# A change to a kernel

A Trainium2 kernel in raw Bass. Each change is traced through the code before it is run; then its result is given, and at the end why.

## The inputs

The reference program's inputs, by name, type and shape:

~~~text
x: float32 [12500, 64]
src: int32 [212500]
dst: int32 [212500]
edge_attr_16: float32 [212500, 16]
L0_gnn_enc_W: float32 [64, 64]
L0_gnn_enc_b: float32 [64]
L0_gnn_msg_W1: float32 [3, 144, 64]
L0_gnn_msg_b1: float32 [3, 64]
L0_gnn_msg_W2: float32 [3, 64, 64]
L0_gnn_msg_b2: float32 [3, 64]
L0_gnn_gru_Wih: float32 [3, 64, 192]
L0_gnn_gru_Whh: float32 [3, 64, 192]
L0_gnn_gru_bih: float32 [3, 192]
L0_gnn_gru_bhh: float32 [3, 192]
L0_gnn_ro_W1: float32 [64, 64]
L0_gnn_ro_b1: float32 [64]
L0_gnn_ro_W2: float32 [64, 64]
L0_gnn_ro_b2: float32 [64]
~~~

## The kernel

This version passes the check below. Parts that the changes do not touch are left out, as marked.

~~~python
import concourse.bass as bass
from concourse import mybir
from contextlib import ExitStack
F32 = mybir.dt.float32
BF16 = mybir.dt.bfloat16
I32 = mybir.dt.int32
U32 = mybir.dt.uint32
ALU = mybir.AluOpType
ACT = mybir.ActivationFunctionType
AX = mybir.AxisListType
LAYERS = 3
HID = 64
EDGE_DIM = 16
NODES = 12500
EDGES = 212500
EDGE_TILES = 8
STEP = EDGE_TILES * 128
STEPS = -(-EDGES // STEP)
WINDOW = 96
FEATS = WINDOW + EDGE_DIM
KEDGE = FEATS + 1
LOOP_STEPS = 8
LOOPS = STEPS // LOOP_STEPS
CHUNK = 468
CPART = CHUNK // 4
CHUNKS = -(-NODES // CHUNK)
LOOPED = CHUNKS - 1
HALF = LOOP_STEPS // 2
NPAD = CHUNKS * CHUNK
NWIN = NPAD + WINDOW
MAX_PASSES = NODES // WINDOW + 1
LAST_PART = (NODES - (CHUNKS - 1) * CHUNK) // 4
GATHER_SLOTS = 4
CREDIT = GATHER_SLOTS
PAIRS = CHUNKS // 2
X_PIECES = [(0, 2), (2, 10), (10, CHUNKS)]
assert CHUNKS == 2 * PAIRS + 1 and LOOPED == LOOPS
GRU_OPS = 6
NORM_OPS = 9
EPS = 1e-5
def build(nc, io):
    with ExitStack() as ctx:
        def sb(name, shape, dt=F32):
            return ctx.enter_context(nc.sbuf_tensor(name, shape, dt))
        def sem(name):
            return ctx.enter_context(nc.semaphore(name))
        p_tab = [nc.dram_tensor(f"p_tab{l}", [NPAD, HID], F32).ap() for l in range(LAYERS)]
        q_tab = [nc.dram_tensor(f"q_tab{l}", [NWIN, HID], F32).ap() for l in range(LAYERS)]
        range_tab = nc.dram_tensor("range_tab", [2, STEPS], F32).ap()
        ident = sb("ident", [128, 128], BF16)
        zeros = sb("zeros", [128, CHUNK])
        iota_i = sb("iota_i", [128, WINDOW], I32)
        stair_i = sb("stair_i", [1, STEPS], I32)
        stair = sb("stair", [1, STEPS])
        rungs_i = sb("rungs_i", [1, MAX_PASSES], I32)
        rungs = sb("rungs", [1, MAX_PASSES])
        enc_w = sb("enc_w", [HID, 2 * HID])
        enc_b = sb("enc_b", [128, 1])
        w1_nodes = sb("w1_nodes", [128, LAYERS, 2 * HID])
        w2t_b2 = sb("w2t_b2", [HID, LAYERS, HID + 1])
        wih = sb("wih", [HID, LAYERS, 3 * HID])
        gate_w = sb("gate_w", [128, LAYERS, 4 * HID])
# ... lines 63 to 73 left out
        rel = sb("rel", [128, STEPS, EDGE_TILES])
# ... lines 75 to 86 left out
        state = sb("state", [128, NWIN])
# ... lines 88 to 93 left out
        pick = [sb(f"pick{s}", [128, STEP]) for s in range(2)]
        source = sb("source", [128, LAYERS, 2, HID])
        pre = [sb(f"pre{s}", [128, EDGE_TILES, HID]) for s in range(2)]
        msg = [sb(f"msg{s}", [128, EDGE_TILES, HID + 1]) for s in range(2)]
        h_enc = [sb(f"h_enc{s}", [128, CHUNK]) for s in range(2)]
        chunk = sb("chunk", [128, CHUNK])
        chunk_deg = sb("chunk_deg", [128, CHUNK])
        zr = sb("zr", [128, CHUNK])
# ... lines 102 to 108 left out
        hid = sb("hid", [HID + 1, CHUNK])
# ... lines 110 to 120 left out
        bank = [ctx.enter_context(nc.psum_tensor(f"bank{i}", [128, 512], F32)) for i in range(5)]
        iota_ps = bank[0][:, 0:WINDOW]
        sum_ps = bank[1]
        zr_ps, n_ps, pq_ps = bank[2], bank[3], bank[4]
        hott_ps = ctx.enter_context(nc.psum_tensor("hott_ps", [128, STEP], BF16))
        pre_ps = [ctx.enter_context(nc.psum_tensor(f"pre_ps{s}", [128, EDGE_TILES, HID], F32)) for s in range(2)]
# ... lines 127 to 129 left out
        weights_in = sem("weights_in")
# ... lines 131 to 136 left out
        zero_rows = sem("zero_rows")
        zeroed = sem("zeroed")
        cleared = sem("cleared")
        sums_clear = sem("sums_clear")
        bias_ready = sem("bias_ready")
        x_in = [sem(f"x_in{q}") for q in range(len(X_PIECES))]
        enc_in = sem("enc_in")
        enc_ps = sem("enc_ps")
        enc_h = sem("enc_h")
        enc_kept = sem("enc_kept")
        enc_projected = sem("enc_projected")
        enc_staged = sem("enc_staged")
        stored = [sem(f"stored{s}") for s in range(2)]
# ... lines 150 to 153 left out
        hot_t_ready = sem("hot_t_ready")
        hot_ready = sem("hot_ready")
        flipped = sem("flipped")
        pick_ready = sem("pick_ready")
        combined = sem("combined")
        added = sem("added")
        msg_ready = sem("msg_ready")
        scattered = sem("scattered")
        summed = sem("summed")
        windows = sem("windows")
        window_step = sem("window_step")
        pass_read = sem("pass_read")
        chunk_in = sem("chunk_in")
        gates_ps = sem("gates_ps")
        zr_ready = sem("zr_ready")
        gru = sem("gru")
        n_ready = sem("n_ready")
# ... lines 171 to 179 left out
        out_done = sem("out_done")
        def done(k):
            return k + (CREDIT + 1)
        def slot_free(k, slots=2):
            return k + (CREDIT + 1 - slots)
        def single_free(k):
            return k + CREDIT
        def arrivals(k, s, each, slots=2):
            return (k - s) * (each // slots) + each
        def cols(c):
            return bass.ds(c * CHUNK, CHUNK)
        def before(l, c):
            return c + l * CHUNKS
# ... lines 193 to 197 left out
        def settle(eng):
            eng.sem_inc(pace, 1)
        def load_flags(eng):
            eng.wait_ge(windows, 1)
            return (eng.value_load(flags[0:1, 0:1], min_val=1, max_val=MAX_PASSES),
                    eng.value_load(flags[0:1, 1:2], min_val=0, max_val=STEPS + MAX_PASSES))
        def run_layer(eng, l, passes, slow, lead=None, front=None, back=None, trail=None, chunk_stage=None, end_pass=None,
                      end_passes=None):
            k0 = 0 if l == 0 else passes * (l * STEPS)
            last = k0 + passes * STEPS - 1
            def part(what, i, k, g, j):
                if what:
                    n = i * LOOP_STEPS + j
                    what(l, n, k + n, g + n, j % GATHER_SLOTS)
            def round_of_steps(i, k, g, with_chunks, first=False, final=False):
                for j in range(LOOP_STEPS):
                    if j + 2 < LOOP_STEPS or not final:
                        part(lead, i, k, g, j + 2)
                    if j + 1 < LOOP_STEPS or not final:
                        part(front, i, k, g, j + 1)
                    if j or not first:
                        part(trail, i, k, g, j - 1)
                    part(back, i, k, g, j)
                    if with_chunks and chunk_stage:
                        if not final:
                            chunk_stage(l, j, i - 1, k + i * LOOP_STEPS - 1)
                        else:
                            half = j // HALF
                            for stage_n in range(2 * (j % HALF), 2 * (j % HALF) + 2):
                                chunk_stage(l, stage_n, i - 1 + half, k + i * LOOP_STEPS + half * HALF - 1)
            def one_pass(k, g, with_chunks):
                part(lead, 0, k, g, 0)
                part(lead, 0, k, g, 1)
                part(front, 0, k, g, 0)
                round_of_steps(0, k, g, False, first=True)
                with eng.Fori(1, LOOPS - 1) as i:
                    round_of_steps(i, k, g, with_chunks)
                round_of_steps(LOOPS - 1, k, g, with_chunks, final=True)
                part(trail, LOOPS - 1, k, g, LOOP_STEPS - 1)
            with eng.If(slow == 0):
                one_pass(k0, l * STEPS, True)
            with eng.Else():
                with eng.Fori(0, passes) as w:
                    one_pass(k0 + w * STEPS, 0, False)
                    if end_pass:
                        end_pass(l, w, k0 + w * STEPS + (STEPS - 1))
                if end_passes:
                    end_passes(l)
                if chunk_stage:
                    with eng.Fori(0, LOOPED) as c:
                        for j in range(LOOP_STEPS):
                            chunk_stage(l, j, c, last)
            if chunk_stage:
                for j in range(LOOP_STEPS):
                    chunk_stage(l, j, LOOPED, last)
        def chunk_rows(table, c):
            rows = table.rearrange("(c p j) f -> c p j f", p=CPART, j=4)
            return rows[bass.ds(c, 1)].rearrange("o p j f -> (o p) j f")
        enc_h_ps = [zr_ps, n_ps]
        enc_pq_ps = [pq_ps, sum_ps]
        def pq_view(ps):
            return ps[0:CPART, :].rearrange("p (j t f) -> p j t f", j=4, t=2)
        block = ctx.enter_context(nc.Block())
        @block.sync
        def _(sp):
            for t in range(2):
                sp.dma_start(enc_w[:, t * HID:(t + 1) * HID], io["enc_W"]).then_inc(enc_in, 16)
            sp.dma_start(enc_b[HID:128, :], io["enc_b"]).then_inc(enc_in, 16)
            sp.dma_start(w1_nodes[HID:128], io["w1_nodes"]).then_inc(enc_in, 16)
            for q, (first, end) in enumerate(X_PIECES):
                piece = slice(first * CHUNK, end * CHUNK)
                sp.dma_start(state[0:HID, piece], io["x_t"][:, piece]).then_inc(x_in[q], 16)
                if q == 0:
                    sp.dma_start(dst_steps, io["dst_steps"]).then_inc(steps_in, 16)
            sp.dma_start(dst_i[:], io["dst"]).then_inc(dst_in, 16)
            def enc_store(c, s):
                sp.wait_ge(enc_staged, done(c))
                settle(sp)
                sp.dma_start(chunk_rows(p_tab[0], c), stage[s][:, 0]).then_inc(stored[s], 16)
                sp.dma_start(chunk_rows(q_tab[0][0:NPAD, :], c), stage[s][:, 1]).then_inc(stored[s], 16)
            with sp.Fori(0, PAIRS) as i:
                for s in range(2):
                    enc_store(i * 2 + s, s)
            enc_store(CHUNKS - 1, 0)
            sp.wait_ge(zeroed, 1)
            for l in range(LAYERS):
                sp.dma_start(q_tab[l][NPAD:NWIN, :], zeros[0:WINDOW, 0:HID]).then_inc(zero_rows, 16)
            passes, slow = load_flags(sp)
            def lead(l, m, k, g, s):
                sp.wait_ge(added, slot_free(k, GATHER_SLOTS))
                settle(sp)
                sp.dma_start(idx[s][:], io["src"][bass.ds(m, 1)].rearrange("o p g -> (o p) g")).then_inc(idx_in[s], 16)
            def front(l, m, k, g, s):
                s = s % 2
                if isinstance(m, int) and m == 0:
                    all_stored(sp, l)
                sp.wait_ge(combined, slot_free(k))
                settle(sp)
                sp.dma_start(pick[s][WINDOW:FEATS, :], io["edge_t"][bass.ds(m, 1)].rearrange("o d e -> (o d) e")).then_inc(edge_in[s], 16)
                base = sp.value_load(base_i[0:1, bass.ds(m, 1)], min_val=0, max_val=NODES)
                sp.dma_start(source[0:WINDOW, l, s, :], q_tab[l][bass.ds(base, WINDOW), :]).then_inc(edge_in[s], 16)
            def end_pass(l, w, k):
                sp.sem_inc(pass_read, 1)
                sp.wait_ge(windows, (passes + 1) * l + w + 2)
                settle(sp)
            def end_passes(l):
                sp.wait_ge(windows, (passes + 1) * (l + 1) + 1)
                settle(sp)
            def chunk_stage(l, j, c, last):
                if l == LAYERS - 1 and j == 2:
                    sp.wait_ge(norm, c * NORM_OPS + 1)
                    settle(sp)
                    sp.dma_start(x_rows[:], chunk_rows(io["x_pad"], c)).then_inc(xr_in, 16)
            sp.wait_ge(cleared, 1)
            sp.wait_ge(zero_rows, 16 * LAYERS)
            for l in range(LAYERS):
                run_layer(sp, l, passes, slow, lead, front, None, None, chunk_stage, end_pass, end_passes)
        @block.gpsimd
        def _(pool):
            nc.gpsimd.memset(ident[:], 1.0).then_inc(consts, 1)
            nc.gpsimd.iota(iota_i[:], pattern=[[1, WINDOW]], base=0, channel_multiplier=0)
            final = (LOOPS - 1) * LOOP_STEPS
            nc.gpsimd.iota(stair_i[:, 0:final], pattern=[[CHUNK, LOOPS - 1], [0, LOOP_STEPS]], base=0, channel_multiplier=0)
            nc.gpsimd.iota(stair_i[:, final:STEPS], pattern=[[CHUNK, 2], [0, HALF]], base=(LOOPS - 1) * CHUNK,
                           channel_multiplier=0)
            nc.gpsimd.iota(rungs_i[:], pattern=[[WINDOW, MAX_PASSES]], base=0, channel_multiplier=0)
            pool.wait_ge(consts, 1)
            nc.gpsimd.affine_select(out=ident[:], in_=ident[:], compare_op=ALU.is_equal, fill=0.0, base=0,
                                    pattern=[[-1, 128]], channel_multiplier=1).then_inc(consts, 1)
            pool.dma_start(w2t_b2[:], io["w2t_b2"]).then_inc(weights_in, 16)
            pool.dma_start(wih[:], io["wih"]).then_inc(weights_in, 16)
            pool.dma_start(bias_zr[:], io["bih"][0:128, :]).then_inc(weights_in, 16)
            pool.dma_start(bias_hzr[:], io["bhh"][0:128, :]).then_inc(weights_in, 16)
            pool.dma_start(bias_in[:], io["bih"][128:192, :]).then_inc(weights_in, 16)
            pool.dma_start(bias_hn[HID:128, :], io["bhh"][128:192, :]).then_inc(weights_in, 16)
            pool.wait_ge(reduced, 1)
            with nc.allow_non_contiguous_dma(reason="two numbers for each partition, once"):
                for k in range(2):
                    pool.dma_start(range_tab[k:k + 1, :].rearrange("o (p j) -> (o p) j", j=2),
                                   low_high[:, k, :]).then_inc(range_out, 16)
            pool.dma_start(ro_w1[HID:128, :], io["ro_W1"]).then_inc(weights_in, 16)
            pool.dma_start(ro_b1[:], io["ro_b1"]).then_inc(weights_in, 16)
            pool.wait_ge(range_out, 32)
            pool.dma_start(base_all[:], range_tab[0:1, :].to_broadcast([128, STEPS])).then_inc(range_in, 16)
            pool.dma_start(base_f[:], range_tab[0:1, :]).then_inc(range_in, 16)
            pool.dma_start(high_f[:], range_tab[1:2, :]).then_inc(range_in, 16)
            pool.dma_start(ro_w2b[:], io["ro_w2b"]).then_inc(weights_in, 16)
            for s in range(2):
                pool.dma_start(source[WINDOW:KEDGE, :, s, :], io["w1_edge"]).then_inc(weights_in, 16)
            pool.wait_ge(setup, 1)
            pool.dma_start(gate_w[HID:128, :, 0:2 * HID], io["whh"][:, :, 0:2 * HID]).then_inc(weights_in, 16)
            pool.dma_start(gate_w[HID:128, :, 3 * HID:4 * HID], io["whh"][:, :, 2 * HID:3 * HID]).then_inc(weights_in, 16)
            pool.wait_ge(consts, 2)
            nc.gpsimd.memset(state[0:HID, NPAD:NWIN], 0.0).then_inc(sums_clear, 1)
            pool.wait_ge(sums_clear, 1)
            nc.gpsimd.memset(degree[HID:HID + 1, :], 0.0).then_inc(sums_clear, 1)
            passes, slow = load_flags(pool)
            def lead(l, m, k, g, s):
                pool.wait_ge(idx_in[s], arrivals(k, s, 16, GATHER_SLOTS))
                pool.wait_ge(added, slot_free(k, GATHER_SLOTS))
                settle(pool)
                for g in range(EDGE_TILES):
                    pool.indirect_dma_start(
                        out=p_src[s][:, g, :], out_offset=None, in_=p_tab[l],
                        in_offset=bass.IndirectOffsetOnAxis(ap=idx[s][:, g:g + 1], axis=0)).then_inc(gathered[s], 16)
            def end_pass(l, w, k):
                pool.wait_ge(added, done(k))
                settle(pool)
                pool.inc_swdge_sem(gathered, [16 * EDGE_TILES * STEPS // GATHER_SLOTS] * GATHER_SLOTS, mode="sub")
                pool.sem_inc(pass_read, 1)
            for l in range(LAYERS):
                all_stored(pool, l)
                run_layer(pool, l, passes, slow, lead, end_pass=end_pass)
        @block.tensor
        def _(pe):
            pe.sem_inc(enc_ps, CREDIT)
            pe.sem_inc(enc_projected, CREDIT)
            pe.sem_inc(flipped, CREDIT)
            pe.sem_inc(combined, CREDIT)
            pe.sem_inc(scattered, CREDIT)
            pe.sem_inc(projected, 1)
            pe.sem_inc(hid_ps, 1)
            def enc_hidden(c, s):
                pe.wait_ge(enc_h, slot_free(c))
                settle(pe)
                nc.tensor.matmul(enc_h_ps[s][:, 0:CHUNK], enc_w[:], state[0:HID, cols(c)], start=True, stop=True).then_inc(enc_ps, 1)
            def enc_project(c, s):
                pe.wait_ge(enc_h, done(c))
                pe.wait_ge(enc_staged, slot_free(c))
                hn = h_enc[s][:].rearrange("q (p j) -> q j p", j=4)
                for j in range(4):
                    last = nc.tensor.matmul(enc_pq_ps[s][0:CPART, j * 128:(j + 1) * 128], hn[HID:128, j, :],
                                            w1_nodes[HID:128, 0, :], start=True, stop=True)
                last.then_inc(enc_projected, 1)
            pe.wait_ge(enc_in, 64)
            for q, (first, end) in enumerate(X_PIECES):
                pe.wait_ge(x_in[q], 16)
                if q == 0:
                    enc_hidden(0, 0)
                    enc_hidden(1, 1)
                else:
                    with pe.Fori(first // 2, end // 2) as i:
                        for s in range(2):
                            enc_project(i * 2 + (s - 2), s)
                            enc_hidden(i * 2 + s, s)
            enc_project(CHUNKS - 3, 0)
            enc_hidden(CHUNKS - 1, 0)
            enc_project(CHUNKS - 2, 1)
            enc_project(CHUNKS - 1, 0)
            pe.wait_ge(weights_in, 16 * 13)
            for l in range(LAYERS):
                pe.wait_ge(enc_h, done(CHUNKS - 1))
                if l:
                    pe.wait_ge(vw_sb, l)
                nc.tensor.matmul(zr_ps[0:HID + 1, 0:3 * HID], w2t_b2[:, l, :], wih[:, l, :], start=True, stop=True).then_inc(vw_ps, 1)
            pe.wait_ge(vw_sb, LAYERS)
            pe.wait_ge(cleared, 1)
            pe.wait_ge(consts, 2)
            pe.wait_ge(enc_staged, done(CHUNKS - 1))
            passes, slow = load_flags(pe)
            def lead(l, m, k, g, s):
                s = s % 2
                pe.wait_ge(hot_t_ready, done(k))
                pe.wait_ge(pick_ready, single_free(k))
                for g in range(EDGE_TILES):
                    last = nc.tensor.transpose(hott_ps[0:WINDOW, g * 128:(g + 1) * 128], hot_t[s][:, g, :], ident[:])
                last.then_inc(flipped, 1)
            def front(l, m, k, g, s):
                s = s % 2
                pe.wait_ge(pick_ready, done(k))
                pe.wait_ge(edge_in[s], arrivals(k, s, 32))
                pe.wait_ge(added, slot_free(k))
                for g in range(EDGE_TILES):
                    last = nc.tensor.matmul(pre_ps[s][:, g, :], pick[s][0:KEDGE, g * 128:(g + 1) * 128],
                                            source[0:KEDGE, l, s, :], start=True, stop=True)
                last.then_inc(combined, 1)
            def back(l, m, k, g, s):
                s = s % 2
                pe.wait_ge(hot_ready, done(k))
                pe.wait_ge(msg_ready, done(k))
                pe.wait_ge(summed, single_free(k))
                for g in range(EDGE_TILES):
                    last = nc.tensor.matmul(sum_ps[0:HID + 1, 0:WINDOW], msg[s][:, g, :], hot[s][:, g, :],
                                            start=(g == 0), stop=(g == EDGE_TILES - 1))
                last.then_inc(scattered, 1)
            def chunk_stage(l, j, c, last):
                n = before(l, c)
                if j == 0:
                    pe.wait_ge(chunk_in, n + 1)
                    if l == LAYERS - 1:
                        pe.wait_ge(hid_ready, c + 1)
                    for ps, g in ((zr_ps, 0), (n_ps, 2 * HID)):
                        nc.tensor.matmul(ps[:, 0:CHUNK], gate_w[:, l, g:g + 128], chunk[:], start=True, stop=False)
                        end = nc.tensor.matmul(ps[:, 0:CHUNK], deg_w[HID:HID + 1, l, g:g + 128],
                                               chunk_deg[HID:HID + 1, :], start=False, stop=True)
                    end.then_inc(gates_ps, 1)
                if j == 3:
                    pe.wait_ge(gru, GRU_OPS * (n + 1) + 1)
                    if l < LAYERS - 1:
                        pe.wait_ge(staged, n + 1)
                        hn = h_next[:].rearrange("q (p j) -> q j p", j=4)
                        for q in range(4):
                            end = nc.tensor.matmul(pq_ps[0:CPART, q * 128:(q + 1) * 128], hn[HID:128, q, :],
                                                   w1_nodes[HID:128, l + 1, :], start=True, stop=True)
                        end.then_inc(projected, 1)
                    else:
                        settle(pe)
                        nc.tensor.matmul(zr_ps[0:HID, 0:CHUNK], ro_w1[HID:128, :], h_next[HID:128, :],
                                         start=True, stop=True).then_inc(hid_ps, 1)
                if j == 4 and l == LAYERS - 1:
                    pe.wait_ge(hid_ready, c + 2)
                    pe.wait_ge(norm, c * NORM_OPS + 1)
                    hv = hid[:].rearrange("q (p j) -> q j p", j=4)
                    for q in range(4):
                        end = nc.tensor.matmul(pq_ps[0:CPART, q * HID:(q + 1) * HID], hv[:, q, :], ro_w2b[:],
                                               start=True, stop=True)
                    end.then_inc(y_ps, 1)
            for l in range(LAYERS):
                if l == LAYERS - 1:
                    pe.wait_ge(staged, CHUNKS * l + 1)
                run_layer(pe, l, passes, slow, lead, front, back, None, chunk_stage)
        @block.scalar
        def _(act):
            for credit in (enc_kept, enc_staged):
                act.sem_inc(credit, CREDIT)
            def enc_chunk(c, s, n_stored):
                act.wait_ge(enc_h, done(c))
                nc.scalar.copy(state[HID:128, cols(c)], h_enc[s][HID:128, :]).then_inc(enc_kept, 1)
                act.wait_ge(enc_projected, done(c))
                if n_stored is not None:
                    act.wait_ge(stored[s], n_stored)
                nc.scalar.copy(stage[s][:].rearrange("p t j f -> p j t f"), pq_view(enc_pq_ps[s])).then_inc(enc_staged, 1)
            for c in range(2):
                enc_chunk(c, c, None)
# ... lines 492 to 496 left out
            for l in range(LAYERS):
                act.wait_ge(vw_ps, l + 1)
                nc.scalar.copy(gate_w[0:HID, l, 0:3 * HID], zr_ps[0:HID, 0:3 * HID])
                nc.scalar.copy(deg_w[HID:HID + 1, l, 0:3 * HID], zr_ps[HID:HID + 1, 0:3 * HID]).then_inc(vw_sb, 1)
            passes, slow = load_flags(act)
            act.wait_ge(cleared, 1)
            act.wait_ge(bias_ready, 1)
            for credit in (pick_ready, msg_ready):
                act.sem_inc(credit, CREDIT)
            for credit in (staged, h_kept, hid_ready):
                act.sem_inc(credit, 1)
            act.sem_inc(out_done, 16)
            act.wait_ge(enc_kept, done(CHUNKS - 1))
            def lead(l, m, k, g, s):
                s = s % 2
                act.wait_ge(flipped, done(k))
                act.wait_ge(combined, slot_free(k))
                nc.scalar.copy(pick[s][0:WINDOW, :], hott_ps[0:WINDOW, :]).then_inc(pick_ready, 1)
            def back(l, m, k, g, s):
                s = s % 2
                act.wait_ge(added, done(k))
                act.wait_ge(scattered, slot_free(k))
                nc.scalar.activation(msg[s][:, :, 0:HID], pre[s][:], ACT.Relu).then_inc(msg_ready, 1)
            def chunk_stage(l, j, c, last):
                n = before(l, c)
                if j == 0:
                    act.wait_ge(summed, done(last))
                    act.wait_ge(gru, n * GRU_OPS + 1)
                    if l:
                        act.wait_ge(h_kept, CHUNKS * l + 1)
                    nc.scalar.copy(chunk[:], state[:, cols(c)])
                    nc.scalar.copy(chunk_deg[HID:HID + 1, :], degree[HID:HID + 1, cols(c)]).then_inc(chunk_in, 1)
                if j == 1:
                    act.wait_ge(gates_ps, n + 1)
                    nc.scalar.activation(zr[:], zr_ps[:, 0:CHUNK], ACT.Sigmoid, bias=bias_zr[:, l:l + 1]).then_inc(zr_ready, 1)
                if j == 2:
                    act.wait_ge(gru, GRU_OPS * n + 4)
                    nc.scalar.activation(n_hi[HID:128, :], npre[:], ACT.Tanh, bias=bias_in[:, l:l + 1]).then_inc(n_ready, 1)
                if j == 3 and l < LAYERS - 1:
                    act.wait_ge(gru, GRU_OPS * (n + 1) + 1)
                    nc.scalar.copy(state[HID:128, cols(c)], h_next[HID:128, :]).then_inc(h_kept, 1)
                if j == 4 and l < LAYERS - 1:
                    act.wait_ge(projected, n + 2)
                    act.wait_ge(stored[0], stored_before(l, c))
                    nc.scalar.copy(stage[0][:].rearrange("p t j f -> p j t f"), pq_view(pq_ps)).then_inc(staged, 1)
                    act.wait_ge(staged, n + 2)
                    act.dma_start(chunk_rows(p_tab[l + 1], c), stage[0][:, 0]).then_inc(stored[0], 16)
                    act.dma_start(chunk_rows(q_tab[l + 1][0:NPAD, :], c), stage[0][:, 1]).then_inc(stored[0], 16)
                if j == 4 and l == LAYERS - 1:
                    act.wait_ge(hid_ps, c + 2)
                    act.wait_ge(norm, c * NORM_OPS + 1)
                    nc.scalar.activation(hid[0:HID, :], zr_ps[0:HID, 0:CHUNK], ACT.Relu, bias=ro_b1[:]).then_inc(hid_ready, 1)
                if j == 6 and l == LAYERS - 1:
                    act.wait_ge(norm, c * NORM_OPS + 8)
                    nc.scalar.activation(sd[:], veps[:], ACT.Sqrt).then_inc(sd_ready, 1)
                if j == 7 and l == LAYERS - 1:
                    act.wait_ge(norm, (c + 1) * NORM_OPS + 1)
                    if isinstance(c, int) and c == CHUNKS - 1:
                        act.dma_start(io["out"][c * CHUNK:NODES, :].rearrange("(p j) f -> p j f", j=4),
                                      y_out[0:LAST_PART]).then_inc(out_done, 16)
                    else:
                        act.dma_start(chunk_rows(io["out"][0:(CHUNKS - 1) * CHUNK, :], c), y_out[:]).then_inc(out_done, 16)
            for l in range(LAYERS):
                run_layer(act, l, passes, slow, lead, None, back, None, chunk_stage)
            act.wait_ge(out_done, 16 * (CHUNKS + 1))
        @block.vector
        def _(dve):
            for credit in (enc_h, hot_t_ready, hot_ready, added, summed):
                dve.sem_inc(credit, CREDIT)
            dve.sem_inc(gru, 1)
            dve.sem_inc(norm, 1)
            nc.vector.memset(zeros[:], 0.0).then_inc(zeroed, 1)
            nc.vector.memset(gate_w[:], 0.0)
            nc.vector.memset(deg_w[:], 0.0).then_inc(setup, 1)
            dve.wait_ge(enc_in, 64)
            dve.wait_ge(zeroed, 1)
            def enc_chunk(c, s):
                dve.wait_ge(enc_ps, done(c))
                dve.wait_ge(enc_kept, slot_free(c))
                dve.wait_ge(enc_projected, slot_free(c))
                nc.vector.tensor_scalar(h_enc[s][HID:128, :], enc_h_ps[s][HID:128, 0:CHUNK], enc_b[HID:128, :],
                                        None, ALU.add).then_inc(enc_h, 1)
                nc.vector.tensor_copy(state[0:HID, cols(c)], zeros[0:HID, :]).then_inc(sums_clear, 1)
            for c in range(2):
                enc_chunk(c, c)
            dve.wait_ge(steps_in, 16)
            nc.vector.tensor_reduce(low_high[:, 0, :], dst_steps, AX.X, ALU.min)
            nc.vector.tensor_reduce(low_high[:, 1, :], dst_steps, AX.X, ALU.max).then_inc(reduced, 1)
            with dve.Fori(1, 5) as i:
                for s in range(2):
                    enc_chunk(i * 2 + s, s)
            chain = [1]
            def link(op):
                chain[0] += 1
                op.then_inc(setup, 1)
                dve.wait_ge(setup, chain[0])
# ... lines 593 to 606 left out
            link(nc.vector.scalar_tensor_tensor(slow_f[:], passes_f[:], -1.0, late_n[:], ALU.add, ALU.add))
            nc.vector.tensor_copy(flags[0:1, 0:1], passes_f[:])
            nc.vector.tensor_copy(flags[0:1, 1:2], slow_f[:]).then_inc(windows, 1)
            with dve.Fori(5, PAIRS) as i:
                for s in range(2):
                    enc_chunk(i * 2 + s, s)
            enc_chunk(CHUNKS - 1, 0)
            nc.vector.tensor_tensor(rel[:], dst_i[:], base_all[:].unsqueeze(2).to_broadcast([128, STEPS, EDGE_TILES]), ALU.subtract)
            nc.vector.memset(hid[HID:HID + 1, :], 1.0)
            for s in range(2):
                nc.vector.memset(pick[s][WINDOW:128, :], 1.0)
                last = nc.vector.memset(msg[s][:], 1.0)
            last.then_inc(cleared, 1)
            dve.wait_ge(weights_in, 16 * 13)
            nc.vector.tensor_tensor(bias_zr[:], bias_zr[:], bias_hzr[:], ALU.add).then_inc(bias_ready, 1)
            dve.wait_ge(sums_clear, 2 + CHUNKS)
            dve.wait_ge(cleared, 1)
            passes, slow = load_flags(dve)
            def rel_of(m):
                return rel[:, bass.ds(m, 1), :].rearrange("p o g -> p (o g)").unsqueeze(2).to_broadcast([128, EDGE_TILES, WINDOW])
            node = iota_ps.unsqueeze(1).to_broadcast([128, EDGE_TILES, WINDOW])
            def lead(l, m, k, g, s):
                s = s % 2
                dve.wait_ge(flipped, slot_free(k))
                nc.vector.tensor_tensor(hot_t[s][:], rel_of(m), node, ALU.is_equal).then_inc(hot_t_ready, 1)
            def front(l, m, k, g, s):
                s = s % 2
                dve.wait_ge(scattered, slot_free(k))
                nc.vector.tensor_tensor(hot[s][:], rel_of(m), node, ALU.is_equal).then_inc(hot_ready, 1)
            def back(l, m, k, g, s):
                r, s = s, s % 2
                dve.wait_ge(gathered[r], arrivals(g, r, 16 * EDGE_TILES, GATHER_SLOTS))
                dve.wait_ge(combined, done(k))
                dve.wait_ge(msg_ready, slot_free(k))
                nc.vector.tensor_tensor(pre[s][:], pre_ps[s][:], p_src[r][:], ALU.add).then_inc(added, 1)
            def trail(l, m, k, g, s):
                base = dve.value_load(base_i[0:1, bass.ds(m, 1)], min_val=0, max_val=NODES)
                dve.wait_ge(scattered, done(k))
                dve.wait_ge(summed, single_free(k))
                here = bass.ds(base, WINDOW)
                nc.vector.tensor_tensor(state[0:HID, here], sum_ps[0:HID, 0:WINDOW], state[0:HID, here], ALU.add)
                nc.vector.tensor_tensor(degree[HID:HID + 1, here], sum_ps[HID:HID + 1, 0:WINDOW],
                                        degree[HID:HID + 1, here], ALU.add).then_inc(summed, 1)
            def end_pass(l, w, k):
                dve.wait_ge(hot_ready, done(k))
                dve.wait_ge(pass_read, (passes * l + w + 1) * 2)
                nc.vector.tensor_scalar(rel[:], rel[:], float(-WINDOW), None, ALU.add)
                nc.vector.tensor_scalar(start_f[:], start_f[:], float(WINDOW), None, ALU.add).then_inc(window_step, 1)
                dve.wait_ge(window_step, (passes + 1) * l + w + 1)
                nc.vector.tensor_scalar(base_i[:], start_f[:], float(NODES), None, ALU.min).then_inc(windows, 1)
                dve.wait_ge(windows, (passes + 1) * l + w + 2)
                settle(dve)
            def end_passes(l):
                nc.vector.tensor_tensor(rel[:], dst_i[:], base_all[:].unsqueeze(2).to_broadcast([128, STEPS, EDGE_TILES]), ALU.subtract)
                nc.vector.tensor_copy(start_f[:], base_f[:]).then_inc(window_step, 1)
                nc.vector.tensor_scalar(base_i[:], base_f[:], float(NODES), None, ALU.min).then_inc(windows, 1)
                dve.wait_ge(windows, (passes + 1) * (l + 1) + 1)
                settle(dve)
            def chunk_stage(l, j, c, last):
                n = before(l, c)
                g0 = GRU_OPS * n + 1
                if j == 1:
                    dve.wait_ge(chunk_in, n + 1)
                    dve.wait_ge(summed, done(last))
                    nc.vector.tensor_copy(state[0:HID, cols(c)], zeros[0:HID, :])
                    nc.vector.tensor_copy(degree[HID:HID + 1, cols(c)], zeros[HID:HID + 1, :]).then_inc(gru, 1)
                    dve.wait_ge(zr_ready, n + 1)
                    nc.vector.scalar_tensor_tensor(rn[:], n_ps[HID:128, 0:CHUNK], bias_hn[HID:128, l:l + 1], zr[HID:128, :],
                                                   ALU.add, ALU.mult).then_inc(gru, 1)
                    dve.wait_ge(gru, g0 + 2)
                    nc.vector.tensor_tensor(npre[:], n_ps[0:HID, 0:CHUNK], rn[:], ALU.add).then_inc(gru, 1)
                if j == 2:
                    dve.wait_ge(n_ready, n + 1)
                    nc.vector.tensor_tensor(diff[:], chunk[HID:128, :], n_hi[HID:128, :], ALU.subtract).then_inc(gru, 1)
                    dve.wait_ge(gru, g0 + 4)
                    nc.vector.tensor_tensor(zdiff[HID:128, :], zr[0:HID, :], diff[:], ALU.mult).then_inc(gru, 1)
                    dve.wait_ge(gru, g0 + 5)
                    if l < LAYERS - 1:
                        dve.wait_ge(projected, n + 1)
                        dve.wait_ge(h_kept, n + 1)
                    else:
                        dve.wait_ge(hid_ps, c + 1)
                    nc.vector.tensor_tensor(h_next[HID:128, :], n_hi[HID:128, :], zdiff[HID:128, :], ALU.add).then_inc(gru, 1)
                if j == 5 and l == LAYERS - 1:
                    n0 = c * NORM_OPS + 1
                    dve.wait_ge(y_ps, c + 1)
                    dve.wait_ge(xr_in, c * 16 + 16)
                    nc.vector.tensor_tensor(y[:], pq_ps[0:CPART, 0:4 * HID].rearrange("p (j f) -> p j f", j=4), x_rows[:], ALU.add).then_inc(norm, 1)
                    dve.wait_ge(norm, n0 + 1)
                    nc.vector.tensor_reduce(ysum[:], y[:], AX.X, ALU.add).then_inc(norm, 1)
                    dve.wait_ge(norm, n0 + 2)
                    nc.vector.tensor_scalar(ymean[:], ysum[:], 1.0 / HID, None, ALU.mult).then_inc(norm, 1)
                    dve.wait_ge(norm, n0 + 3)
                    nc.vector.tensor_tensor(yc[:], y[:], ymean[:].unsqueeze(2).to_broadcast([CPART, 4, HID]), ALU.subtract).then_inc(norm, 1)
                    dve.wait_ge(norm, n0 + 4)
                    nc.vector.tensor_tensor(ysq[:], yc[:], yc[:], ALU.mult).then_inc(norm, 1)
                    dve.wait_ge(norm, n0 + 5)
                    nc.vector.tensor_reduce(vsum[:], ysq[:], AX.X, ALU.add).then_inc(norm, 1)
                    dve.wait_ge(norm, n0 + 6)
                    nc.vector.tensor_scalar(veps[:], vsum[:], 1.0 / HID, EPS, ALU.mult, ALU.add).then_inc(norm, 1)
                if j == 6 and l == LAYERS - 1:
                    n0 = c * NORM_OPS + 1
                    dve.wait_ge(sd_ready, c + 1)
                    nc.vector.reciprocal(rstd[:], sd[:]).then_inc(norm, 1)
                    dve.wait_ge(norm, n0 + 8)
                    dve.wait_ge(out_done, c * 16 + 16)
                    nc.vector.tensor_tensor(y_out[:], yc[:], rstd[:].unsqueeze(2).to_broadcast([CPART, 4, HID]), ALU.mult).then_inc(norm, 1)
# ... lines 714 to 717 left out
def kernel(**inputs):
# ... lines 719 to 734 left out
    arrays = {
# ... lines 736 to 739 left out
        "dst_steps": dst.reshape(STEPS // 2, 2, STEP),
        "edge_t": edge.reshape(STEPS, STEP, EDGE_DIM).transpose(0, 2, 1),
        "enc_W": a["enc_W"],
        "enc_b": a["enc_b"][:, None],
        "w1_nodes": np.concatenate([w1[:, :HID], w1[:, HID:2 * HID]], 2).transpose(1, 0, 2),
        "w1_edge": np.concatenate([w1[:, 2 * HID:], a["msg_b1"][:, None]], 1).transpose(1, 0, 2),
        "w2t_b2": np.concatenate([a["msg_W2"], a["msg_b2"][:, None]], 1).transpose(2, 0, 1),
# ... lines 747 to 755 left out
    io = {}
    for name, v in arrays.items():
# ... lines 758 to 761 left out
        io[name] = nc.dram_tensor(f"in_{name}", v.shape, dt, kind="ExternalInput").ap()
    io["out"] = nc.dram_tensor("out", (NODES, HID), F32, kind="ExternalOutput").ap()
# ... lines 764 to 767 left out
~~~

## The check

Each version is built for the chip and then run in the instruction-level simulator with its race detector on. The run must end, and the outputs must be finite and agree with the reference within bounds. A version can fail by a data race, a semaphore race, a deadlock, NaN or inf, wrong values, a read of memory that it has not written, or a refusal by the build. The simulator fills memory that was never written with NaN and refuses most reads of bytes that still belong to an earlier tile.

## Change 1, to the kernel above

~~~diff
--- before.py
+++ after.py
@@ -34,6 +34,8 @@
 CREDIT = GATHER_SLOTS
 PAIRS = CHUNKS // 2
 X_PIECES = [(0, 2), (2, 10), (10, CHUNKS)]
+SETUP_PAIR = 8
+ONES = 5
 assert CHUNKS == 2 * PAIRS + 1 and LOOPED == LOOPS
 GRU_OPS = 6
 NORM_OPS = 9
@@ -54,8 +56,10 @@
         stair = sb("stair", [1, STEPS])
         rungs_i = sb("rungs_i", [1, MAX_PASSES], I32)
         rungs = sb("rungs", [1, MAX_PASSES])
-        enc_w = sb("enc_w", [HID, 2 * HID])
+        enc_w = sb("enc_w", [128, HID])
         enc_b = sb("enc_b", [128, 1])
+        enc_wt_b = sb("enc_wt_b", [128, HID + 1])
+        enc_w1 = sb("enc_w1", [HID + 1, 2 * HID])
         w1_nodes = sb("w1_nodes", [128, LAYERS, 2 * HID])
         w2t_b2 = sb("w2t_b2", [HID, LAYERS, HID + 1])
         wih = sb("wih", [HID, LAYERS, 3 * HID])
@@ -95,7 +99,7 @@
         source = sb("source", [128, LAYERS, 2, HID])
         pre = [sb(f"pre{s}", [128, EDGE_TILES, HID]) for s in range(2)]
         msg = [sb(f"msg{s}", [128, EDGE_TILES, HID + 1]) for s in range(2)]
-        h_enc = [sb(f"h_enc{s}", [128, CHUNK]) for s in range(2)]
+        x_one = [sb(f"x_one{s}", [HID + 1, CHUNK]) for s in range(2)]
         chunk = sb("chunk", [128, CHUNK])
         chunk_deg = sb("chunk_deg", [128, CHUNK])
         zr = sb("zr", [128, CHUNK])
@@ -139,11 +143,11 @@
         cleared = sem("cleared")
         sums_clear = sem("sums_clear")
         bias_ready = sem("bias_ready")
+        enc_in = sem("enc_in")
         x_in = [sem(f"x_in{q}") for q in range(len(X_PIECES))]
-        enc_in = sem("enc_in")
-        enc_ps = sem("enc_ps")
-        enc_h = sem("enc_h")
-        enc_kept = sem("enc_kept")
+        w1_ps = sem("w1_ps")
+        w1_sb = sem("w1_sb")
+        enc_x = sem("enc_x")
         enc_projected = sem("enc_projected")
         enc_staged = sem("enc_staged")
         stored = [sem(f"stored{s}") for s in range(2)]
@@ -164,6 +168,8 @@
         window_step = sem("window_step")
         pass_read = sem("pass_read")
         chunk_in = sem("chunk_in")
+        enc_ps = sem("enc_ps")
+        enc_h = sem("enc_h")
         gates_ps = sem("gates_ps")
         zr_ready = sem("zr_ready")
         gru = sem("gru")
@@ -253,23 +259,23 @@
         def chunk_rows(table, c):
             rows = table.rearrange("(c p j) f -> c p j f", p=CPART, j=4)
             return rows[bass.ds(c, 1)].rearrange("o p j f -> (o p) j f")
-        enc_h_ps = [zr_ps, n_ps]
         enc_pq_ps = [pq_ps, sum_ps]
         def pq_view(ps):
             return ps[0:CPART, :].rearrange("p (j t f) -> p j t f", j=4, t=2)
         block = ctx.enter_context(nc.Block())
         @block.sync
         def _(sp):
-            for t in range(2):
-                sp.dma_start(enc_w[:, t * HID:(t + 1) * HID], io["enc_W"]).then_inc(enc_in, 16)
-            sp.dma_start(enc_b[HID:128, :], io["enc_b"]).then_inc(enc_in, 16)
+            sp.dma_start(enc_wt_b[HID:128, :], io["enc_wt_b"]).then_inc(enc_in, 16)
             sp.dma_start(w1_nodes[HID:128], io["w1_nodes"]).then_inc(enc_in, 16)
             for q, (first, end) in enumerate(X_PIECES):
                 piece = slice(first * CHUNK, end * CHUNK)
-                sp.dma_start(state[0:HID, piece], io["x_t"][:, piece]).then_inc(x_in[q], 16)
+                sp.dma_start(state[HID:128, piece], io["x_t"][:, piece]).then_inc(x_in[q], 16)
                 if q == 0:
                     sp.dma_start(dst_steps, io["dst_steps"]).then_inc(steps_in, 16)
             sp.dma_start(dst_i[:], io["dst"]).then_inc(dst_in, 16)
+            sp.wait_ge(zeroed, 1)
+            for l in range(LAYERS):
+                sp.dma_start(q_tab[l][NPAD:NWIN, :], zeros[0:WINDOW, 0:HID]).then_inc(zero_rows, 16)
             def enc_store(c, s):
                 sp.wait_ge(enc_staged, done(c))
                 settle(sp)
@@ -279,9 +285,6 @@
                 for s in range(2):
                     enc_store(i * 2 + s, s)
             enc_store(CHUNKS - 1, 0)
-            sp.wait_ge(zeroed, 1)
-            for l in range(LAYERS):
-                sp.dma_start(q_tab[l][NPAD:NWIN, :], zeros[0:WINDOW, 0:HID]).then_inc(zero_rows, 16)
             passes, slow = load_flags(sp)
             def lead(l, m, k, g, s):
                 sp.wait_ge(added, slot_free(k, GATHER_SLOTS))
@@ -308,7 +311,7 @@
                     sp.wait_ge(norm, c * NORM_OPS + 1)
                     settle(sp)
                     sp.dma_start(x_rows[:], chunk_rows(io["x_pad"], c)).then_inc(xr_in, 16)
-            sp.wait_ge(cleared, 1)
+            sp.wait_ge(cleared, ONES)
             sp.wait_ge(zero_rows, 16 * LAYERS)
             for l in range(LAYERS):
                 run_layer(sp, l, passes, slow, lead, front, None, None, chunk_stage, end_pass, end_passes)
@@ -324,6 +327,8 @@
             pool.wait_ge(consts, 1)
             nc.gpsimd.affine_select(out=ident[:], in_=ident[:], compare_op=ALU.is_equal, fill=0.0, base=0,
                                     pattern=[[-1, 128]], channel_multiplier=1).then_inc(consts, 1)
+            pool.dma_start(enc_w[HID:128, :], io["enc_W"]).then_inc(weights_in, 16)
+            pool.dma_start(enc_b[HID:128, :], io["enc_b"]).then_inc(weights_in, 16)
             pool.dma_start(w2t_b2[:], io["w2t_b2"]).then_inc(weights_in, 16)
             pool.dma_start(wih[:], io["wih"]).then_inc(weights_in, 16)
             pool.dma_start(bias_zr[:], io["bih"][0:128, :]).then_inc(weights_in, 16)
@@ -348,7 +353,13 @@
             pool.dma_start(gate_w[HID:128, :, 0:2 * HID], io["whh"][:, :, 0:2 * HID]).then_inc(weights_in, 16)
             pool.dma_start(gate_w[HID:128, :, 3 * HID:4 * HID], io["whh"][:, :, 2 * HID:3 * HID]).then_inc(weights_in, 16)
             pool.wait_ge(consts, 2)
-            nc.gpsimd.memset(state[0:HID, NPAD:NWIN], 0.0).then_inc(sums_clear, 1)
+            ones = (pick[0][WINDOW:128, :], msg[0][:], pick[1][WINDOW:128, :], msg[1][:], hid[HID:HID + 1, :])
+            for n, rows in enumerate(ones):
+                if n:
+                    pool.wait_ge(cleared, n)
+                nc.gpsimd.memset(rows, 1.0).then_inc(cleared, 1)
+            pool.wait_ge(cleared, ONES)
+            nc.gpsimd.memset(state[0:HID, :], 0.0).then_inc(sums_clear, 1)
             pool.wait_ge(sums_clear, 1)
             nc.gpsimd.memset(degree[HID:HID + 1, :], 0.0).then_inc(sums_clear, 1)
             passes, slow = load_flags(pool)
@@ -370,48 +381,35 @@
                 run_layer(pool, l, passes, slow, lead, end_pass=end_pass)
         @block.tensor
         def _(pe):
-            pe.sem_inc(enc_ps, CREDIT)
             pe.sem_inc(enc_projected, CREDIT)
             pe.sem_inc(flipped, CREDIT)
             pe.sem_inc(combined, CREDIT)
             pe.sem_inc(scattered, CREDIT)
             pe.sem_inc(projected, 1)
             pe.sem_inc(hid_ps, 1)
-            def enc_hidden(c, s):
-                pe.wait_ge(enc_h, slot_free(c))
-                settle(pe)
-                nc.tensor.matmul(enc_h_ps[s][:, 0:CHUNK], enc_w[:], state[0:HID, cols(c)], start=True, stop=True).then_inc(enc_ps, 1)
+            pe.wait_ge(enc_in, 32)
+            nc.tensor.matmul(zr_ps[0:HID + 1, 0:2 * HID], enc_wt_b[HID:128, :], w1_nodes[HID:128, 0, :],
+                             start=True, stop=True).then_inc(w1_ps, 1)
+            pe.wait_ge(w1_sb, 1)
             def enc_project(c, s):
-                pe.wait_ge(enc_h, done(c))
+                pe.wait_ge(enc_x, done(c))
                 pe.wait_ge(enc_staged, slot_free(c))
-                hn = h_enc[s][:].rearrange("q (p j) -> q j p", j=4)
+                xv = x_one[s][:].rearrange("q (p j) -> q j p", j=4)
                 for j in range(4):
-                    last = nc.tensor.matmul(enc_pq_ps[s][0:CPART, j * 128:(j + 1) * 128], hn[HID:128, j, :],
-                                            w1_nodes[HID:128, 0, :], start=True, stop=True)
+                    last = nc.tensor.matmul(enc_pq_ps[s][0:CPART, j * 128:(j + 1) * 128], xv[:, j, :],
+                                            enc_w1[:], start=True, stop=True)
                 last.then_inc(enc_projected, 1)
-            pe.wait_ge(enc_in, 64)
-            for q, (first, end) in enumerate(X_PIECES):
-                pe.wait_ge(x_in[q], 16)
-                if q == 0:
-                    enc_hidden(0, 0)
-                    enc_hidden(1, 1)
-                else:
-                    with pe.Fori(first // 2, end // 2) as i:
-                        for s in range(2):
-                            enc_project(i * 2 + (s - 2), s)
-                            enc_hidden(i * 2 + s, s)
-            enc_project(CHUNKS - 3, 0)
-            enc_hidden(CHUNKS - 1, 0)
-            enc_project(CHUNKS - 2, 1)
+            with pe.Fori(0, PAIRS) as i:
+                for s in range(2):
+                    enc_project(i * 2 + s, s)
             enc_project(CHUNKS - 1, 0)
-            pe.wait_ge(weights_in, 16 * 13)
+            pe.wait_ge(weights_in, 16 * 15)
             for l in range(LAYERS):
-                pe.wait_ge(enc_h, done(CHUNKS - 1))
                 if l:
                     pe.wait_ge(vw_sb, l)
                 nc.tensor.matmul(zr_ps[0:HID + 1, 0:3 * HID], w2t_b2[:, l, :], wih[:, l, :], start=True, stop=True).then_inc(vw_ps, 1)
             pe.wait_ge(vw_sb, LAYERS)
-            pe.wait_ge(cleared, 1)
+            pe.wait_ge(cleared, ONES)
             pe.wait_ge(consts, 2)
             pe.wait_ge(enc_staged, done(CHUNKS - 1))
             passes, slow = load_flags(pe)
@@ -446,6 +444,11 @@
                     pe.wait_ge(chunk_in, n + 1)
                     if l == LAYERS - 1:
                         pe.wait_ge(hid_ready, c + 1)
+                    if l == 0:
+                        settle(pe)
+                        nc.tensor.matmul(n_ps[HID:128, 0:CHUNK], enc_w[HID:128, :], chunk[HID:128, :],
+                                         start=True, stop=True).then_inc(enc_ps, 1)
+                        pe.wait_ge(enc_h, c + 1)
                     for ps, g in ((zr_ps, 0), (n_ps, 2 * HID)):
                         nc.tensor.matmul(ps[:, 0:CHUNK], gate_w[:, l, g:g + 128], chunk[:], start=True, stop=False)
                         end = nc.tensor.matmul(ps[:, 0:CHUNK], deg_w[HID:HID + 1, l, g:g + 128],
@@ -478,11 +481,10 @@
                 run_layer(pe, l, passes, slow, lead, front, back, None, chunk_stage)
         @block.scalar
         def _(act):
-            for credit in (enc_kept, enc_staged):
-                act.sem_inc(credit, CREDIT)
+            act.sem_inc(enc_staged, CREDIT)
+            act.wait_ge(w1_ps, 1)
+            nc.scalar.copy(enc_w1[:], zr_ps[0:HID + 1, 0:2 * HID]).then_inc(w1_sb, 1)
             def enc_chunk(c, s, n_stored):
-                act.wait_ge(enc_h, done(c))
-                nc.scalar.copy(state[HID:128, cols(c)], h_enc[s][HID:128, :]).then_inc(enc_kept, 1)
                 act.wait_ge(enc_projected, done(c))
                 if n_stored is not None:
                     act.wait_ge(stored[s], n_stored)
@@ -499,14 +501,13 @@
                 nc.scalar.copy(gate_w[0:HID, l, 0:3 * HID], zr_ps[0:HID, 0:3 * HID])
                 nc.scalar.copy(deg_w[HID:HID + 1, l, 0:3 * HID], zr_ps[HID:HID + 1, 0:3 * HID]).then_inc(vw_sb, 1)
             passes, slow = load_flags(act)
-            act.wait_ge(cleared, 1)
+            act.wait_ge(cleared, ONES)
             act.wait_ge(bias_ready, 1)
             for credit in (pick_ready, msg_ready):
                 act.sem_inc(credit, CREDIT)
             for credit in (staged, h_kept, hid_ready):
                 act.sem_inc(credit, 1)
             act.sem_inc(out_done, 16)
-            act.wait_ge(enc_kept, done(CHUNKS - 1))
             def lead(l, m, k, g, s):
                 s = s % 2
                 act.wait_ge(flipped, done(k))
@@ -561,28 +562,32 @@
             act.wait_ge(out_done, 16 * (CHUNKS + 1))
         @block.vector
         def _(dve):
-            for credit in (enc_h, hot_t_ready, hot_ready, added, summed):
+            for credit in (enc_x, hot_t_ready, hot_ready, added, summed):
                 dve.sem_inc(credit, CREDIT)
             dve.sem_inc(gru, 1)
             dve.sem_inc(norm, 1)
             nc.vector.memset(zeros[:], 0.0).then_inc(zeroed, 1)
+            for s in range(2):
+                last = nc.vector.memset(x_one[s][HID:HID + 1, :], 1.0)
             nc.vector.memset(gate_w[:], 0.0)
             nc.vector.memset(deg_w[:], 0.0).then_inc(setup, 1)
-            dve.wait_ge(enc_in, 64)
-            dve.wait_ge(zeroed, 1)
             def enc_chunk(c, s):
-                dve.wait_ge(enc_ps, done(c))
-                dve.wait_ge(enc_kept, slot_free(c))
                 dve.wait_ge(enc_projected, slot_free(c))
-                nc.vector.tensor_scalar(h_enc[s][HID:128, :], enc_h_ps[s][HID:128, 0:CHUNK], enc_b[HID:128, :],
-                                        None, ALU.add).then_inc(enc_h, 1)
-                nc.vector.tensor_copy(state[0:HID, cols(c)], zeros[0:HID, :]).then_inc(sums_clear, 1)
-            for c in range(2):
-                enc_chunk(c, c)
+                nc.vector.tensor_copy(x_one[s][0:HID, :], state[HID:128, cols(c)]).then_inc(enc_x, 1)
+            dve.wait_ge(x_in[0], 16)
+            enc_chunk(0, 0)
+            enc_chunk(1, 1)
             dve.wait_ge(steps_in, 16)
             nc.vector.tensor_reduce(low_high[:, 0, :], dst_steps, AX.X, ALU.min)
+            dve.wait_ge(x_in[1], 16)
+            enc_chunk(2, 0)
+            enc_chunk(3, 1)
             nc.vector.tensor_reduce(low_high[:, 1, :], dst_steps, AX.X, ALU.max).then_inc(reduced, 1)
-            with dve.Fori(1, 5) as i:
+            with dve.Fori(2, X_PIECES[1][1] // 2) as i:
+                for s in range(2):
+                    enc_chunk(i * 2 + s, s)
+            dve.wait_ge(x_in[2], 16)
+            with dve.Fori(X_PIECES[1][1] // 2, SETUP_PAIR) as i:
                 for s in range(2):
                     enc_chunk(i * 2 + s, s)
             chain = [1]
@@ -607,20 +612,14 @@
             link(nc.vector.scalar_tensor_tensor(slow_f[:], passes_f[:], -1.0, late_n[:], ALU.add, ALU.add))
             nc.vector.tensor_copy(flags[0:1, 0:1], passes_f[:])
             nc.vector.tensor_copy(flags[0:1, 1:2], slow_f[:]).then_inc(windows, 1)
-            with dve.Fori(5, PAIRS) as i:
+            with dve.Fori(SETUP_PAIR, PAIRS) as i:
                 for s in range(2):
                     enc_chunk(i * 2 + s, s)
             enc_chunk(CHUNKS - 1, 0)
             nc.vector.tensor_tensor(rel[:], dst_i[:], base_all[:].unsqueeze(2).to_broadcast([128, STEPS, EDGE_TILES]), ALU.subtract)
-            nc.vector.memset(hid[HID:HID + 1, :], 1.0)
-            for s in range(2):
-                nc.vector.memset(pick[s][WINDOW:128, :], 1.0)
-                last = nc.vector.memset(msg[s][:], 1.0)
-            last.then_inc(cleared, 1)
-            dve.wait_ge(weights_in, 16 * 13)
+            dve.wait_ge(weights_in, 16 * 15)
             nc.vector.tensor_tensor(bias_zr[:], bias_zr[:], bias_hzr[:], ALU.add).then_inc(bias_ready, 1)
-            dve.wait_ge(sums_clear, 2 + CHUNKS)
-            dve.wait_ge(cleared, 1)
+            dve.wait_ge(sums_clear, 2)
             passes, slow = load_flags(dve)
             def rel_of(m):
                 return rel[:, bass.ds(m, 1), :].rearrange("p o g -> p (o g)").unsqueeze(2).to_broadcast([128, EDGE_TILES, WINDOW])
@@ -665,6 +664,10 @@
             def chunk_stage(l, j, c, last):
                 n = before(l, c)
                 g0 = GRU_OPS * n + 1
+                if j == 0 and l == 0:
+                    dve.wait_ge(enc_ps, c + 1)
+                    nc.vector.tensor_scalar(chunk[HID:128, :], n_ps[HID:128, 0:CHUNK], enc_b[HID:128, :], None,
+                                            ALU.add).then_inc(enc_h, 1)
                 if j == 1:
                     dve.wait_ge(chunk_in, n + 1)
                     dve.wait_ge(summed, done(last))
@@ -740,6 +743,7 @@
         "dst_steps": dst.reshape(STEPS // 2, 2, STEP),
         "edge_t": edge.reshape(STEPS, STEP, EDGE_DIM).transpose(0, 2, 1),
         "enc_W": a["enc_W"],
+        "enc_wt_b": np.concatenate([a["enc_W"].T, a["enc_b"][:, None]], 1),
         "enc_b": a["enc_b"][:, None],
         "w1_nodes": np.concatenate([w1[:, :HID], w1[:, HID:2 * HID]], 2).transpose(1, 0, 2),
         "w1_edge": np.concatenate([w1[:, 2 * HID:], a["msg_b1"][:, None]], 1).transpose(1, 0, 2),
~~~

### Trace

1. Hunks in order.
- Constants `SETUP_PAIR = 8`, `ONES = 5`.
- Buffers: `enc_w` becomes [128, 64]; new `enc_wt_b` [128, 65] and `enc_w1` [65, 128]; `h_enc` becomes `x_one` [65, 468] x2.
- Semaphores: `enc_kept` goes; `w1_ps`, `w1_sb`, `enc_x` come; `enc_ps` and `enc_h` get a new use.
- SP: x lands in `state[HID:128]`; `enc_in` carries 2 DMAs; `zero_rows` DMAs move before the stores; `cleared` wait becomes 5.
- Pool: two more `weights_in` DMAs, five memsets to 1.0, a memset of all `state[0:HID]`.
- PE: folded weight product, projection from `x_one`, hidden state formed in layer 0's stage 0.
- ACT: copies `enc_w1`, drops the state copy.
- DVE: ones rows, x copies interleaved with setup, add of `enc_b` into `chunk`; waits on `enc_in`, `zeroed`, `cleared` go.
- Host: array `enc_wt_b`.

2. Folded product. The operand `enc_wt_b[HID:128, :]` is K=64, M=65, and `w1_nodes[HID:128, 0, :]` is K=64, N=128. Both start at partition 64, and the output is `zr_ps[0:65, 0:128]`. The host's [enc_W.T | b], transposed by the matmul, gives rows enc_W @ w1 and b @ w1. The old result was (enc_W.T x + b).T w1, so [x;1].T times this matrix matches. `enc_in` is 2 x 16 = 32, as waited. ACT copies [65, 128] under `w1_ps`, PE waits `w1_sb`. The later vw matmuls reuse `zr_ps` only after that wait, so removing the final `enc_h` wait uncovers no reader.

3. Who writes `x_one` row 64? DVE memsets it without its own increment, and the variable `last` is unused. The later `tensor_copy` on DVE increments `enc_x`, and PE waits `enc_x` >= 5 for c=0. Is the memset complete by then? The Trainium skill's page on PSUM says VectorE's queue is strict FIFO, and the VectorE page that the next operation normally starts after the pipe drains, but it warns that a same-engine read-after-write is not covered. Here the reader is PE behind a later completion, with the two large memsets of `gate_w` and `deg_w` between. The question closes on that increment.

4. Slots of `x_one`. `slot_free(c)` = c+3, with 4 credits on `enc_projected`. For c=0 it is 3 and passes. For c=2 it is 5, which needs projection 0. For c=26 it is 29, which needs projections 0 to 24. PE waits `enc_x` at c+5 (31 at c=26) and `enc_staged` at c+3 for the PSUM slot. ACT waits `enc_projected` at c+5. No cycle: SP's stores wait only for `enc_staged` and the early `zeroed`.

5. x pieces. CHUNKS=27, PAIRS=13. DVE waits `x_in[0]` for chunks 0,1; `x_in[1]` before 2,3 and the Fori(2,5), chunks 4 to 9; `x_in[2]` before Fori(5,8), chunks 10 to 15; Fori(8,13) does 16 to 25; the last is 26. Each copy has its piece. The copy moves partitions 64-127 to 0-63 with one input. ACT later reads x in `state[:, cols(c)]`; it is ordered by `x_in` -> `enc_x` -> `enc_projected`.

6. `reduced` and `low_high`. The min reduction now has two chunks behind it and the max reduction increments `reduced` after both. Those chunks wait on `enc_projected`, which PE supplies without Pool's range work. The view `dst_steps` is defined in an omitted line. Pool's new memsets come after its `wait_ge(reduced, 1)`, so even an overlap with them would be ordered.

7. Counts. `weights_in` was 6+2+1+2+2 = 13 DMAs; two more make 15, and PE and DVE both wait for 240. This also covers `enc_w` and `enc_b`. `cleared`: Pool increments 1 to 5, each memset after the previous value. SP, PE and ACT wait for 5, so the DMA into `pick[s][96:112]`, ACT's writes of `msg`, and the matmuls come after. `hid[64]` is read only by PE. Memset starts at partitions 96, 0 and 64 touch SBUF only, legal for Pool. DVE itself touches neither `pick` nor `msg`.

8. Sums. Pool clears `state[0:64]` over all NWIN columns, then degree; `sums_clear` reaches 2 and DVE waits for 2 before any `trail`. SP's x DMA and DVE's x reads use rows 64-127, disjoint. ACT reads the sums only behind `summed`.

9. Does DVE still order its read of `zeros` without the `zeroed` wait? `zeros` is written before `deg_w`, whose memset makes `setup` 1. The first `link` waits `setup` >= 2, after that completion. There is also SP's `zeroed` wait, then its idx DMA, Pool's gathers, and DVE's `gathered` wait. Closed.

10. Layer 0, stage 0, c=0. ACT waits `summed` and `gru` >= 1, copies `chunk` (sums and x), and `chunk_in` becomes 1. PE multiplies `enc_w[64:128, :]` by `chunk[64:128]` into `n_ps[64:128]`, giving enc_W.T x; `enc_ps` = 1. DVE waits for it, writes `chunk[HID:128]` with the bias, `enc_h` = 1. PE waits for that before the gate matmuls. PE has finished reading x before DVE overwrites it, and DVE has finished reading `n_ps` before PE writes it again. At c=13, ACT waits `gru` >= 79, which covers the previous `n_ps`, `zr` and `chunk[HID:128]` readers. At c=26 both new semaphores are waited at 27, matching one increment per chunk. No credits remain on them.

11. Does the new rendezvous deadlock? At j=0 DVE runs lead, front, trail of the previous step and back before `chunk_stage`. Of DVE's and ACT's parts, PE's lead, front and back for the same j need only these and ACT's, which also precede ACT's stage. ACT's `summed` wait is the step trailed just before. In the final round at j=4, half=1, last = k+8i+3, and DVE trails step 3 first. In the slow branch each engine runs stages 0 to 7 in order per chunk, after the passes. No cycle.

12. GRU consumers. DVE's `diff` reads `chunk[HID:128]` after `n_ready`, which follows the gates and `enc_h`; it holds h, as in the old code. Stage 3 stores `h_next` over x in `state`; layer 1 reads h and has no encoder step. Both gate matmuls restart their banks with `start=True`, so the bits set in `n_ps` quadrants 2 and 3 do not leak. SBUF growth is about 0.5 KiB, small.

13. `all_stored` and the scalar lines after its first two chunks are partly omitted; nothing printed contradicts them. The riskiest new access is DVE's in-place rewrite of `chunk[HID:128]`, closed by `dve.wait_ge(enc_ps, c + 1)` and `pe.wait_ge(enc_h, c + 1)`. No printed line yields a fault, so a pass is the forecast.

Verdict before the run: it passes the check (chance of passing: 86 in 100).

### Result

The version failed with a data race.

~~~text
RaceCondition: Single-core race (core 0)
READ(rel) without proper synchronization with prior op WRITE(rel) which is DVE instruction #49, but this READ is only synchronized with DVE instructions through #46.
Prior Instruction I-17731 : DVE TensorTensor out=[dt.float32@rel_set:[[1664, 128], [1, 1664]]] in=[dt.int32@dst_i_set:[[1664, 128], [1, 1664]], dt.float32@base_all_set:[[208, 128], [1, 208], [0, 8]]] op=AluOpType.subtract 
Current Instruction I-17757 : DVE TensorTensor wait:S[flipped]>=3 out=[dt.bfloat16@hot_t0_set:[[768, 128], [1, 768]]] in=[dt.float32@rel_set:[[1664, 128], [1, 8], [0, 96]], dt.float32@bank0_set:[[512, 128], [0, 8], [1, 96]]] op=AluOpType.is_equal  update:S[hot_t_ready]++1
~~~

## Trying a fix

The message names the first `hot_t` compare in DVE's `lead`: it reads `rel` while the write, DVE instruction #49, has no completion wait behind it. Its `flipped` >= 3 is met by four credits. The newest completion DVE has seen is likely that of chunk 24's copy, #46, through `slot_free(26)` = 29; chunks 25 and 26 would be #47 and #48. Before the change, `cleared` rose on a DVE memset after the `rel` write, and `dve.wait_ge(cleared, 1)` covered it. The change moved those memsets to Pool and dropped that wait. A repair needs an explicit drain or a DVE wait that covers, directly or through another engine, a DVE completion no earlier than #49. `bias_ready` has one, on the `bias_zr` add, so no new increment is needed. `end_passes` already waits after its `rel` rewrite; no other printed place shows the slip.

~~~diff
--- before.py
+++ after.py
@@ -620,4 +620,5 @@
             dve.wait_ge(weights_in, 16 * 15)
             nc.vector.tensor_tensor(bias_zr[:], bias_zr[:], bias_hzr[:], ALU.add).then_inc(bias_ready, 1)
+            dve.wait_ge(bias_ready, 1)
             dve.wait_ge(sums_clear, 2)
             passes, slow = load_flags(dve)
~~~

The `bias_zr` add follows the `rel` write on DVE, so waiting for its increment covers the write before any compare reads `rel`. `bias_ready` rises once, to 1, and ACT only waits on it, so the count holds. The add waits only for `weights_in`, which needs nothing later from DVE, so no cycle arises. The remaining risk is a second fault hidden in the new layer 0 stage or in omitted lines; the printed waits there appear complete. Chance of passing: 85 in 100.

The patched version passed the check.

The run confirms that the added wait closes the race on `rel` and that nothing else fails the check; the patched version was not run on a chip. It cures the fault with one real wait, which the `bias_zr` add's completion meets. It gives up only DVE's freedom to start `lead` before that add completes. The first try's match of #46 to chunk 24 is inferred by counting back from #49: the printed lines put the copies of chunks 26 and 25 directly before the `rel` write, so the copy of chunk 24 comes third before it. No other printed place needs the same wait.

## Why change 1 failed

The deciding rule is in the message: DVE program order alone does not count as synchronization. Before the change, `last.then_inc(cleared, 1)` on a DVE memset and DVE's own `dve.wait_ge(cleared, 1)` protected the read. What the change left, `dve.wait_ge(sums_clear, 2)`, is fed only by Pool.

The Trainium skill's VectorE page also says that the DRAIN does not make a same-engine read-after-write safe, yet it measured that one intervening DVE operation removes the stale read. Here the `bias_zr` add intervenes, so likely only the checker objects; not run on a chip.

The trace in hindsight. No step visited the `rel` write. Step 1 noted that the DVE `cleared` wait goes, but step 7 recounted only the waits of "SP, PE and ACT" and closed with "DVE itself touches neither `pick` nor `msg`". It treated the wait as serving only the memsets' own bytes.

Step 9 asked the right kind of question about `zeroed` and `zeros`, but it was not put to `cleared`. The printed code showed the answer: between the `rel` subtraction and the first `lead` the only remaining DVE increment is `bias_ready`, with no DVE wait on it, and `lead` starts with a wait for 3 that the initial credit of 4 already meets.

Step 13's "No printed line yields a fault" is therefore false, and its riskiest access was the wrong one. Step 3 cited the same-engine read-after-write warning but applied it only to `x_one`, whose reader is PE. The counts for `weights_in` (15), `cleared` (5), the slots and `gru` (79) recount correctly.

To carry over. When an increment or a wait is moved or deleted, list every earlier access that the pair also ordered, not only those of the instructions that moved. Then check that each later access that conflicts with one of them (two matmuls apart, unless they write one bank and quadrant from different row tiles of one tiling mode) still comes behind a wait that cannot be met, by initial credits or otherwise, before the earlier access has completed, or, on one engine, behind an explicit drain between the two.
